# A change to a kernel

A Trainium2 kernel in raw Bass. Each change is traced through the code before it is run; then its result is given, and at the end why.

## The inputs

From the reference program:

~~~python
kernel_name = 'mk_xattn_seq_d2_seqx_r8_d16588'
_drawn_inputs = setup_inputs
def setup_inputs(seed: int=0):
    np.random.seed(seed)
    _w = jnp.asarray
    def _rec_inputs():
        import jax
        import jax.numpy as jnp
        _rk = jax.random.key(seed)
        x = -0.0002928 + 1 * jax.random.normal(jax.random.fold_in(_rk, 1), (8, 100, 128), jnp.float32)
        _lenS = 100 - jax.random.randint(jax.random.fold_in(_rk, 7), (8,), 0, max(1, 100 // 4) + 1, jnp.int32)
        _lenS2 = 1444 - jax.random.randint(jax.random.fold_in(_rk, 8), (8,), 0, max(1, 1444 // 4) + 1, jnp.int32)
        _ctx_1024P = jax.random.normal(jax.random.fold_in(_rk, 11), (8, 16, 128), jnp.float32)
        _ctx_1024c = jax.random.dirichlet(jax.random.fold_in(_rk, 511), 0.3 * jnp.ones((16,), jnp.float32), (8, 1444))
        _ctx_1024t = jnp.einsum('bsk,bkd->bsd', _ctx_1024c, _ctx_1024P)
        _ctx_1024t = _ctx_1024t * jax.lax.rsqrt(jnp.mean(jnp.square(_ctx_1024t)) + 1e-12) * 0.953939
        ctx_1024 = -1.39393e-06 + 0.999914 * (_ctx_1024t + 0.3 * jax.random.normal(jax.random.fold_in(_rk, 611), (8, 1444, 128), jnp.float32))
        return (x, ctx_1024)
    x, ctx_1024 = _rec_inputs()
    def _L0_xattn_setup():
        import jax, jax.numpy as jnp
        import numpy as np
        B, Q, KV = (2, 256, 256)
        D_MODEL = 128
        N_HEADS = 16
        D_KV = 64
        EPS = 1e-06
        key = jax.random.key(seed)
        ks = jax.random.split(key, 7)
        s = 0.02
        return {'hidden_states': jax.random.normal(ks[0], (B, Q, D_MODEL), jnp.float32), 'key_value_states': jax.random.normal(ks[1], (B, KV, D_MODEL), jnp.float32), 'wq': jax.random.normal(ks[2], (D_MODEL, N_HEADS * D_KV), jnp.float32) * s, 'wk': jax.random.normal(ks[3], (D_MODEL, N_HEADS * D_KV), jnp.float32) * s, 'wv': jax.random.normal(ks[4], (D_MODEL, N_HEADS * D_KV), jnp.float32) * s, 'wo': jax.random.normal(ks[5], (N_HEADS * D_KV, D_MODEL), jnp.float32) * s, 'norm_w': jnp.ones((D_MODEL,), jnp.float32)}
    _L0_xattn_all = _L0_xattn_setup()
    _L0_xattn_in = {k: v for k, v in _L0_xattn_all.items() if k in ('wq', 'wk', 'wv', 'wo', 'norm_w')}
    del _L0_xattn_all
    def _L1_xattn_setup():
        import jax, jax.numpy as jnp
        import numpy as np
        B, SR, SF, D = (8, 256, 256, 128)
        key = jax.random.key(seed)
        k1, k2 = jax.random.split(key)
        H_real = jax.random.normal(k1, (B, SR, D), dtype=jnp.float32)
        H_fake = jax.random.normal(k2, (B, SF, D), dtype=jnp.float32)
        return {'H_real': H_real, 'H_fake': H_fake}
    _L1_xattn_all = _L1_xattn_setup()
    _L1_xattn_in = {k: v for k, v in _L1_xattn_all.items() if k in ()}
    del _L1_xattn_all
    return {'x': x, 'ctx_1024': ctx_1024, 'L0_xattn_wq': _L0_xattn_in['wq'], 'L0_xattn_wk': _L0_xattn_in['wk'], 'L0_xattn_wv': _L0_xattn_in['wv'], 'L0_xattn_wo': _L0_xattn_in['wo'], 'L0_xattn_norm_w': _L0_xattn_in['norm_w']}
def setup_inputs(seed=0):
    import zlib
    import numpy as np
    out = dict(_drawn_inputs(seed))
    spreads = {'L0_xattn_norm_w': (1.0, 0.6)}
    factors = {'L0_xattn_wq': 2.854, 'L0_xattn_wk': 2.956}
    for name, (base, spread) in spreads.items():
        noise = np.random.default_rng([zlib.crc32(name.encode()), seed]).standard_normal(out[name].shape)
        drawn = base * np.exp(spread * noise) if base else spread * noise
        out[name] = jnp.asarray(drawn.astype(out[name].dtype))
    for name, factor in factors.items():
        out[name] = (out[name] * factor).astype(out[name].dtype)
    return out
~~~

## The kernel

This version passes the check below. Parts that the changes do not touch are left out, as marked.

~~~python
from contextlib import ExitStack
import concourse.bass as bass
from concourse import mybir
F32 = mybir.dt.float32
F32R = mybir.dt.float32r
ALU = mybir.AluOpType
ACT = mybir.ActivationFunctionType
AX = mybir.AxisListType
EPS = 1e-6
DH = 64
P = 128
QD = 32
def bass_two_cross_attentions(nc, x, ctx_in, wq, wk, wv, wo, norm_w, out):
    B, Q, D = x.shape
    S = ctx_in.shape[1]
    H = wq.shape[1] // DH
    HP = H // 2
    R = H * Q
    FULL = S // P
    TAIL = S - FULL * P
    TW = TAIL + 1
    MAIN = FULL * P
    SLOTS = FULL + 1
    RUN = SLOTS * QD
    assert D == P and 3 * TW <= P and R % 2 == 0 and B % 2 == 0 and R == 12 * P + 64 and Q > 96
    LATE = -1
    ITEMS = [0, 1, 2, 3, 4, 5, 6, 7, 8, 9, LATE, 12, 10, 11]
    STEPS = len(ITEMS)
    NG = STEPS // 2
    ODD = ITEMS.index(LATE) // 2
    CHUNKS = [(0, 512), (512, 512), (1024, S - 1024)]
    NC = len(CHUNKS)
    TURN_SLOTS = [(0, 4), (4, 4), (8, 3)]
    DMA_LAG, HI_LAG, LO_LAG, PV_LAG = 3, 5, 5, 7
    ACT_MOVES = [[(3, 1)], [(3, 2), (3, 3)]]
    LAST_ACT_MOVES = [(3, 3), (3, 2), (3, 0), (2, 3), (2, 2)]
    TOTAL = STEPS * B + 2 * ODD + PV_LAG + 2
    LAST_LATE = STEPS * B + ITEMS.index(LATE)
    def item_at(step):
        b, s = divmod(step, STEPS)
        if step < 0 or b > B:
            return None
        item = ITEMS[s]
        return item if (1 <= b if item == LATE else b < B) else None
    def rows(item):
        return Q if item == LATE else min(P, R - P * item)
    def quadrants(item):
        return 2 if rows(item) <= 2 * QD else 4
    UPTO = []
    for step in range(STEPS * (B + 1)):
        UPTO.append((UPTO[-1] if UPTO else 0) + (item_at(step) is not None))
    def upto(step):
        return 0 if step < 0 else UPTO[min(step, len(UPTO) - 1)]
    GROUPS = [(b, g) for b in range(B + 1) for g in range(NG)
              if item_at(STEPS * b + 2 * g) is not None or item_at(STEPS * b + 2 * g + 1) is not None]
    def group_at(step, lag):
        b, s = divmod(step - lag, STEPS)
        return ((b, s // 2) if (b, s // 2) in GROUPS else None), s % 2
    def number(group):
        return GROUPS.index(group)
    def tiles(group, piece):
        b, g = group
        there = [t for t in range(2) if item_at(STEPS * b + 2 * g + t) is not None
                 and quadrants(item_at(STEPS * b + 2 * g + t)) > 2 * piece]
        return (there[0], len(there)) if there else None
    END_PAIR, END_LATE = (B - 1, NG - 1), (B, ODD)
    BY_PE = [STEPS * (B - 1) + STEPS - 2, STEPS * (B - 1) + STEPS - 1, LAST_LATE]
    MOVED = [group for group in GROUPS if group not in (END_PAIR, END_LATE)]
    PIECES = [(group, piece) for group in MOVED for piece in range(2) if tiles(group, piece)]
    def act_moves(group, half):
        if group == (B - 1, ODD) and half == 1:
            return LAST_ACT_MOVES
        return ACT_MOVES[half]
    def blocked(step):
        return 2 * (upto(step) - len([t for t in BY_PE if t <= step]))
    def pieces_to(group, piece=1):
        return len([k for k in PIECES if k <= (group, piece)])
    def landed_value(group, piece):
        same = [k for k in MOVED if number(k) % 2 == number(group) % 2 and k <= group and tiles(k, piece)]
        return 16 * 8 * len(same)
    UNITS = []
    for b, g in GROUPS:
        if g != ODD:
            if (b, g) != END_PAIR:
                UNITS.append(("pair", b, g))
        else:
# ... lines 87 to 90 left out
            if b < B:
                UNITS.append(("last", b, g))
    def unit_no(unit):
        return UNITS.index(unit) + 1
    def normed_before(unit):
        return len([u for u in UNITS[:unit_no(unit)] if u[0] != "late"])
    def last_unit_no(group):
        b, g = group
        if g != ODD:
            return unit_no(("pair", b, g))
        return unit_no(("last", b, g)) if b < B else unit_no(("late", b - 1, g))
    def product_at(step):
        group, half = group_at(step, PV_LAG)
        if group is None:
            return None
        b, g = group
        if group == (B - 1, ODD):
            return ("pair",) + END_PAIR, half, 2
        if group == END_PAIR:
            return (("last", B - 1, ODD) if half else ("late", B - 2, ODD)), 0, 1
        if g != ODD:
            return ("pair", b, g), half, 2
        unit = ("late", b - 1, g) if half == 0 else ("last", b, g)
        return (unit, 0, 1) if unit in UNITS else None
    def finished_at(step):
        had = product_at(step - 1)
        return had[0] if had is not None and had[1] == had[2] - 1 else None
    OUT_HEADS = {(7, "A"): range(0, 16)}
    END_HEADS = {(2, "B"): range(0, 4), (3, "B"): range(4, 8), (5, "B"): range(8, 12), (6, "B"): range(12, 15),
                 (7, "A"): range(15, 16)}
    OUT_STEP = 7
    ROW_STEP = 8
    FIN_STEP = 4
    END_FIN_STEP, END_ROW_STEP = ITEMS.index(LATE), 11
    CTX_STEPS = [11, 12, 13]
    ODD_PAIRS = {(2, "A"): 0, (3, "A"): 1, (8, "B"): 2, (9, "A"): 3, (10, "A"): 4, (10, "B"): 5}
    FIRST_PAIRS = {1: 2, 2: 3, 5: 4, 6: 5, 8: 6, 10: 7}
    EVEN_PAIRS = {(1, "A"): 6, (3, "A"): 7}
    SPLIT_STEPS = [4, 5]
    SPLIT_SLOTS = [(0, 6), (6, 11)]
    LO_STEPS = [5, 6]
    CTX0_LO_STEPS = [1, 2]
    STACK_STEP = 4
    FOLD_STEP = 5
    LOAD_STEP = 7
    STORE_STEP = 5
    def folded_at(step):
        had = finished_at(step)
        return had[1] if had is not None and had[0] == "last" else None
    def bank_uses(step, place):
        b, s = divmod(step, STEPS)
# ... lines 142 to 157 left out
    USES = [use for step in range(TOTAL) for place in "AB" for use in bank_uses(step, place)]
    def uses_to(step, place):
        return len([use for t in range(step + 1) for q in "AB" if (t, q) <= (step, place) for use in bank_uses(t, q)])
    def use_no(use):
        return USES.index(use) + 1
    HI_USES = [use for use in USES if use[0] in ("pair", "ctx")]
    def hi_no(use):
        return HI_USES.index(use) + 1
    def head_cols(h):
        at = (h % 2) * HP + h // 2
        return slice(P * at, P * (at + 1))
    with ExitStack() as stack:
        def sb(name, shape, dt=F32):
            return stack.enter_context(nc.sbuf_tensor(name, shape, dt))
        def sem(name):
            return stack.enter_context(nc.semaphore(name))
# ... lines 174 to 209 left out
        with ExitStack() as early:
            def staged(name, shape):
                return early.enter_context(nc.sbuf_tensor(name, shape, F32))
# ... lines 213 to 225 left out
        LO_REGIONS = [0, 1, 3]
        HI_REGIONS = [2, 4]
        def lo_region(group):
            return LO_REGIONS[number(group) % 3]
        def hi_region(group):
            return HI_REGIONS[number(group) % 2]
        def ps(name, banks):
            return stack.enter_context(nc.psum_tensor(name, [P, banks, 512], F32))
        ps_s = ps("ps_s", 6)
        ps_o = ps("ps_o", 1)
        ps_m = ps("ps_m", 1)
        WQK_BANKS = [(0, ps_s[:, 0]), (2, ps_s[:, 2])]
        CTX0_BANKS = [ps_s[:, 4], ps_s[:, 5], ps_s[:, 3]]
        def fold_bank(b):
            return (ps_m[:, 0] if b < B - 1 else ps_s[:, 0])[:, 0:2 * QD]
        PAIR0_BANKS = [ps_m[:, 0], ps_o[:, 0]]
        WEIGHT_BANKS = [ps_s[:, 4], ps_s[:, 5]]
        EARLY = [(1, "A", "wqT", 1, ps_o), (1, "B", "wkT", 1, ps_o), (2, "A", "wqk", 1, ps_o), (2, "B", "wqk", 3, ps_o),
# ... lines 244 to 246 left out
        def early_no(what, i):
            return [use[2:4] for use in EARLY].index((what, i)) + 1
# ... lines 249 to 297 left out
        fold_made = sem("fold_made")
# ... lines 299 to 309 left out
        tail_masked = sem("tail_masked")
        o_normed = sem("o_normed")
        x1_hi_done = sem("x1_hi_done")
        x1_split = sem("x1_split")
        stored = sem("stored")
        def need(eng, semaphore, value):
            if value > 0:
                eng.wait_ge(semaphore, value)
        def of_pair(q, j):
            return q[:, :, 2 * Q * j:2 * Q * (j + 1)].rearrange("p a (h q) -> p h a q", h=2)
        def in_bank(bank):
            return bank[:, 0:4 * Q].rearrange("p (h a q) -> p h a q", h=2, a=2)
        def cT_main(cT, c):
            j0, nj = TURN_SLOTS[c]
            return cT[:, 0:MAIN].rearrange("p (b j i) -> p j b i", b=4, i=QD)[:, j0:j0 + nj]
        def ps_main(bank, c):
            return bank[:, 0:P * TURN_SLOTS[c][1]].rearrange("p (j b i) -> p j b i", b=4, i=QD)
        def cT_tail(cT):
            return cT[:, MAIN:S]
        def ps_tail(bank):
            return bank[:, P * TURN_SLOTS[NC - 1][1]:P * TURN_SLOTS[NC - 1][1] + TAIL]
        def score_tile(step, m):
            at = NC * (step % 2)
            return ps_s[0:m, at:at + NC, :].rearrange("p b n -> p (b n)")[:, 0:S]
        def move(group, a, k):
            t0, nt = tiles(group, a // 2)
            src = blocks[QD * a:QD * (a + 1), number(group) % 2, k, t0:t0 + nt, :, :]
            if group[1] == ODD:
                dst = turned_p[QD * k:QD * (k + 1), lo_region(group)].rearrange("p (t a) s j -> p t a (s j)", t=2)
                return (dst[:, t0:t0 + nt, a, :].bitcast(F32), src.rearrange("p t s j -> p t (s j)"))
            dst = turned_p[QD * k:QD * (k + 1), lo_region(group), 2 * a + t0:2 * a + t0 + nt, :, :]
            return dst.rearrange("p t s j -> p (t s j)").bitcast(F32), src.rearrange("p t s j -> p (t s j)")
        def of_piece(region, group, piece, n):
            t0, nt = tiles(group, piece)
            return turned_p[:, region].rearrange("p (a t) s j -> p a t (s j)", t=2)[
                :, 2 * piece:2 * piece + 2, t0:t0 + nt, 0:n]
        def of_late(region, piece, n):
            return turned_p[:, region, 2 * piece:2 * piece + 2].rearrange("p a s j -> p a (s j)")[:, :, 0:n]
        def last_landed(group):
            return turned_p[:, lo_region(group), 4:6, :, :]
        def last_rows(group, part):
            return turned_p[:, hi_region(group), 4:8].rearrange("p a s j -> p (a s j)")\
                .rearrange("p (s c a i) -> p c a s i", c=2, a=2, i=QD)[:, part]
        def last_slot(group, j, n):
            return turned_p[:, hi_region(group), 4:8].rearrange("p a s j -> p (a s j)")[:, P * j:P * j + n]
        PE_SLOTS = [(0, 4), (4, 8), (8, SLOTS)]
        def pe_region(group, rounded_part):
            if group == END_PAIR:
                q = q_hi if rounded_part else q_lo
                return q[:, :, :].rearrange("p a r -> p (a r)")[:, 0:2 * P * SLOTS]                    .rearrange("p (a s j) -> p a s j", a=8, j=QD)
            return turned_p[:, hi_region(group) if rounded_part else lo_region(group)]
        def pe_tile(group, rounded_part, t, j0, j1):
            if group == END_LATE:
                return pe_region(group, rounded_part)[:, 0:4, j0:j1, :]
            return pe_region(group, rounded_part)[:, t::2, j0:j1, :]
        def pe_bank(half, j0, j1):
            flat = ps_s[:, NC * half:NC * (half + 1), :].rearrange("p b n -> p (b n)")
            return flat[:, P * j0:P * j1].rearrange("p (s a j) -> p a s j", a=4, j=QD)
        block = stack.enter_context(nc.Block())
        @block.sync
        def _(sp):
            def load_ctx(b):
                main = ctx_in[b:b + 1, 0:MAIN, :].rearrange("a (p j) d -> p (a j) d", j=FULL)
                sp.dma_start(ctx_raw[:, 0:FULL, :], main).then_inc(ctx_loaded, 16)
                for k in range(3):
                    sp.dma_start(ctx_raw[k * TW:k * TW + TAIL, FULL, :], ctx_in[b, MAIN:S, :])\
                        .then_inc(ctx_loaded, 16)
# ... lines 377 to 387 left out
            def spread(group):
# ... lines 389 to 400 left out
                for a in range(4):
                    for k in range(4):
                        if tiles(group, a // 2) is not None and (a, k) not in others:
                            sp.dma_start(*move(group, a, k)).then_inc(landed[a // 2][n % 2], 16)
            for step in range(TOTAL):
# ... lines 406 to 424 left out
        def _(pool):
# ... lines 426 to 469 left out
            def split_tail(step):
                item = item_at(step)
                if item is None:
                    return
                m, k = rows(item), upto(step)
# ... lines 475 to 485 left out
            def take_remainder(group, piece):
                if group not in MOVED or tiles(group, piece) is None:
                    return
                pool.wait_ge(rounded, pieces_to(group, piece))
                if group[1] == ODD:
                    t0, nt = tiles(group, piece)
                    if t0 + nt == 2:
# ... lines 493 to 503 left out
            def ctx_lo(b, part):
                j0, j1 = SPLIT_SLOTS[part]
                pool.wait_ge(c_hi_done, 2 * b + part + 1)
                pool.tensor_tensor(c_lo[b % 2][:, j0:j1, :], ctx_raw[:, j0:j1, :],
                                   c_hi[b % 2][:, j0:j1, :].bitcast(F32), ALU.subtract).then_inc(c_lo_done, 1)
            for step in range(TOTAL):
# ... lines 510 to 516 left out
                if s == STACK_STEP and 1 <= b < B:
                    if b >= 2:
                        pool.wait_ge(product, unit_no(("late", b - 2, ODD)))
                    pool.wait_ge(ctx_loaded, 64 * (b + 1))
                    stack_tail(b)
# ... lines 522 to 528 left out
        def _(act):
            def copy_wqk(k):
                i, bank = WQK_BANKS[k]
                act.wait_ge(wqk_made, k + 1)
                act.activation(wqk[:, 512 * i:512 * (i + 1)], bank, ACT.Copy,
                               scale=norm_col[:, 0:1]).then_inc(wqk_ready, 1)
# ... lines 535 to 549 left out
            def round_ctx0(c):
                act.wait_ge(ctx0_turned, c + 1)
                t = act.activation(cT_main(cT_hi[0], c), ps_main(CTX0_BANKS[c], c), ACT.Copy)
                if c == NC - 1:
                    t = act.activation(cT_tail(cT_hi[0]), ps_tail(CTX0_BANKS[c]), ACT.Copy)
                t.then_inc(ctx0_hi, 1)
            def round_pair0(j):
                act.wait_ge(pair0_made, j + 1)
                act.activation(of_pair(q_hi, j), in_bank(PAIR0_BANKS[j]), ACT.Copy).then_inc(pair0_hi, 1)
# ... lines 559 to 590 left out
            def round_turned(group, t, half, c, count):
                j0, j1 = PE_SLOTS[c]
                act.wait_ge(pe_turned, count)
                act.activation(pe_tile(group, True, t, j0, j1), pe_bank(half, j0, j1), ACT.Copy).then_inc(pe_rounded, 1)
            def exponential_by_slot(step, m):
                s = step % STEPS
                scores_of = score_tile(step, m)
                act.activation(probs[step % 2][0:m, 0:MAIN].rearrange("p (j k i) -> p k j i", k=4, i=QD),
                               scores_of[:, 0:MAIN].rearrange("p (k j i) -> p k j i", k=4, i=QD), ACT.Exp,
                               bias=neg_max[0:m, s:s + 1], accum_out=sums[0:m, s:s + 1])
                act.activation(probs[step % 2][0:m, MAIN:S], scores_of[:, MAIN:S], ACT.Exp,
                               bias=neg_max[0:m, s:s + 1],
                               accum_out=tail_sums[0:m, s:s + 1]).then_inc(exped, 1)
# ... lines 604 to 620 left out
            def exponential(step):
                item = item_at(step)
                if item is None:
                    return
                m, s = rows(item), step % STEPS
# ... lines 626 to 637 left out
            def spread_one(group, half):
                if group not in MOVED or tiles(group, 1) is None:
                    return
                b, g = group
# ... lines 642 to 654 left out
            def round_piece(group, piece):
                if group not in MOVED or tiles(group, piece) is None:
                    return
                b, g = group
                n = number(group)
                act.wait_ge(landed[piece][n % 2], landed_value(group, piece))
                if n >= 2:
                    act.wait_ge(product, last_unit_no(GROUPS[n - 2]))
                if g == ODD:
                    t0, nt = tiles(group, piece)
                    if t0 + nt == 2:
# ... lines 666 to 674 left out
            def round_ctx(b, part):
                j0, j1 = SPLIT_SLOTS[part]
                act.activation(c_hi[b % 2][:, j0:j1, :], ctx_raw[:, j0:j1, :], ACT.Copy).then_inc(c_hi_done, 1)
            def copy_part(unit):
                what, b, g = unit
                first, w = {"pair": (2 * P, 2 * P), "late": (P, Q), "last": (D, D + 2 * QD)}[what]
                act.wait_ge(product, unit_no(unit))
                had = UNITS[unit_no(unit) - 2] if unit_no(unit) > 1 else None
                if had is not None and had[0] == "last":
                    act.wait_ge(o_normed, normed_before(had))
                act.activation(o_part[:, 0:w], ps_o[:, 0, first:first + w], ACT.Copy).then_inc(product_part, 1)
            for step in range(TOTAL):
# ... lines 687 to 691 left out
                if step - 1 in BY_PE[0:2]:
                    t = BY_PE.index(step - 1)
                    for c in range(len(PE_SLOTS)):
                        round_turned(END_PAIR, t, t, c, len(PE_SLOTS) * t + c + 1)
                unit = finished_at(step + 1)
                narrow = unit is not None and unit[0] == "last"
                if narrow:
                    copy_part(unit)
                exponential(step)
                if unit is not None and not narrow:
                    copy_part(unit)
                round_bank(step, "B")
                copy_early(step, "B")
                if step < 2:
                    round_ctx(0, step)
                if s in SPLIT_STEPS and 1 <= b < B:
                    if s == SPLIT_STEPS[0]:
                        act.wait_ge(ctx_loaded, 64 * (b + 1))
                        if b >= 2:
                            act.wait_ge(product, unit_no(("late", b - 2, ODD)))
                    round_ctx(b, SPLIT_STEPS.index(s))
        @block.vector
        def _(dve):
# ... lines 715 to 740 left out
            def lo_part(dst, src, hi):
                return dve.tensor_tensor(dst, src, hi.bitcast(F32), ALU.subtract)
            def ctx0_remainder(c):
                dve.wait_ge(ctx0_hi, c + 1)
                t = lo_part(cT_main(cT_lo[0], c), ps_main(CTX0_BANKS[c], c), cT_main(cT_hi[0], c))
                if c == NC - 1:
                    t = lo_part(cT_tail(cT_lo[0]), ps_tail(CTX0_BANKS[c]), cT_tail(cT_hi[0]))
                t.then_inc(ctx0_lo, 1)
            def pair0_remainder(j):
                dve.wait_ge(pair0_hi, j + 1)
                lo_part(of_pair(q_lo, j), in_bank(PAIR0_BANKS[j]), of_pair(q_hi, j)).then_inc(pair0_lo, 1)
            for c in range(NC):
                ctx0_remainder(c)
            for j in range(2):
                pair0_remainder(j)
            def read_bank(step, place, heads=False):
                for use in bank_uses(step, place):
                    what, bb, k = use
                    if (what == "out" and bb < B - 1) != heads:
                        continue
                    if what == "pair":
                        dve.wait_ge(bank_hi, hi_no(use))
                        lo_part(of_pair(q_lo, k), in_bank(ps_m[:, 0]), of_pair(q_hi, k)).then_inc(bank_read, 1)
                    elif what == "ctx":
                        dve.wait_ge(bank_hi, hi_no(use))
                        hi, lo = cT_hi[bb % 2], cT_lo[bb % 2]
                        t = lo_part(cT_main(lo, k), ps_main(ps_m[:, 0], k), cT_main(hi, k))
                        if k == NC - 1:
                            t = lo_part(cT_tail(lo), ps_tail(ps_m[:, 0]), cT_tail(hi))
                        t.then_inc(bank_read, 1)
                    elif what == "out":
                        dve.wait_ge(bank_made, use_no(use))
                        dve.wait_ge(early_read, early_no("x", 1))
                        if bb == B - 1:
                            dve.tensor_tensor(x1_hi[:, :], ps_m[:, 0, 0:Q], x_T[:, bb * Q:(bb + 1) * Q],
                                              ALU.add).then_inc(x1_hi_done, 1)
                        dve.tensor_tensor(x1_T[:, :], ps_m[:, 0, 0:Q], x_T[:, bb * Q:(bb + 1) * Q],
                                          ALU.add).then_inc(bank_read, 1)
                        if bb == B - 1:
                            dve.wait_ge(x1_hi_done, B)
                            dve.wait_ge(bank_read, use_no(use))
                            lo_part(x1_lo[:, :], x1_T[:, :], x1_hi[:, :]).then_inc(x1_split, 1)
                    elif what == "rows":
                        dve.wait_ge(bank_made, use_no(use))
                        dve.tensor_copy(x1_rows[0:Q, :], ps_m[0:Q, 0, 0:D]).then_inc(bank_read, 1)
                    elif what == "final":
                        dve.wait_ge(bank_made, use_no(use))
                        dve.wait_ge(late_inverted, bb + 1)
                        if bb:
                            dve.wait_ge(stored, 16 * bb)
                            dve.wait_ge(bank_read, use_no(("rows", bb, 0)))
                        dve.scalar_tensor_tensor(out=result[0:Q, :], in0=ps_m[0:Q, 0, 0:D],
                                                 scalar=late_rinv[0:Q, 0:1],
                                                 in1=x1_rows[0:Q, :], op0=ALU.mult, op1=ALU.add)\
                            .then_inc(bank_read, 1)
            def take_out(unit):
                what, b, g = unit
                dve_count = unit_no(unit)
                if what == "late":
                    dve.wait_ge(product_part, dve_count)
                    dve.tensor_tensor(late_T[:, :], ps_o[:, 0, 0:Q], o_part[:, 0:Q], ALU.add)\
                        .then_inc(product_out, 1)
                    return
                if g == 0 and b:
                    dve.wait_ge(bank_made, use_no(("out", b - 1, 0)))
                if what == "pair":
                    dve.wait_ge(product_part, dve_count)
                    r0 = P * ITEMS[2 * g]
                    a_by_t = [v.rearrange("p (a t j) -> p a t j", a=4, t=2)
                              for v in (ps_o[:, 0, 0:2 * P], o_part[:, :])]
                    dve.tensor_tensor(o_norm[:, r0:r0 + 2 * P].rearrange("p (t a j) -> p a t j", a=4, t=2), *a_by_t,
                                      ALU.mult).then_inc(o_normed, 1)
                else:
                    dve.wait_ge(product_part, dve_count)
                    dve.tensor_tensor(o_part[:, 0:D], ps_o[:, 0, 0:D], o_part[:, 0:D], ALU.add)\
                        .then_inc(narrow_raw, 1)
            def take_folded(b):
                w = 2 * QD
                dve.wait_ge(fold_made, b + 1)
                dve.tensor_tensor(o_norm[:, R - w:R], fold_bank(b), o_part[:, D:D + w], ALU.mult).then_inc(o_normed, 1)
            def maximum(step):
                item = item_at(step)
                if item is None:
                    return
                m, s = rows(item), step % STEPS
                if step == LAST_LATE:
                    for c, (c0, w) in enumerate(CHUNKS):
                        dve.wait_ge(chunk_scored, c + 1)
                        dve.tensor_reduce(piece_max[0:m, c:c + 1], score_tile(step, m)[:, c0:c0 + w], AX.X, ALU.max)\
                            .then_inc(chunk_maxed, 1)
                    dve.wait_ge(chunk_maxed, NC)
                    dve.tensor_reduce(neg_max[0:m, s:s + 1], piece_max[0:m, :], AX.X, ALU.max,
                                      negate=True).then_inc(maxed, 1)
                    return
                dve.wait_ge(scored, upto(step))
                dve.tensor_reduce(neg_max[0:m, s:s + 1], score_tile(step, m), AX.X, ALU.max,
                                  negate=True).then_inc(maxed, 1)
            def pe_lo(group, t, half, j0, j1, count):
                dve.wait_ge(pe_rounded, count)
                j1 = min(j1, FULL)
                lo_part(pe_tile(group, False, t, j0, j1), pe_bank(half, j0, j1), pe_tile(group, True, t, j0, j1))\
                    .then_inc(pe_remainder, 1)
            def turn_blocks(step):
                item = item_at(step)
                if item is None or step in BY_PE:
                    return
                b, s = divmod(step, STEPS)
                group, t = (b, s // 2), s % 2
                n = number(group)
                m = QD * quadrants(item)
                dst = blocks[0:m, n % 2, :, t, :, :].rearrange("p k s j -> p k (s j)")
                if n >= 2:
                    for piece in range(2):
                        if tiles(GROUPS[n - 2], piece) is not None:
                            dve.wait_ge(landed[piece][n % 2], landed_value(GROUPS[n - 2], piece))
                dve.wait_ge(exped, upto(step))
                dve.transpose(dst[:, :, 0:FULL * QD],
                              probs[step % 2][0:m, 0:MAIN].rearrange("p (k n) -> p k n", k=4))\
                    .then_inc(block_turned, 1)
                dve.wait_ge(tail_split, upto(step))
                dve.transpose(dst[:, :, FULL * QD:RUN], tails[step % 2][0:m, :].rearrange("p (k n) -> p k n", k=4))\
                    .then_inc(block_turned, 1)
            def invert(step):
                item = item_at(step)
                if item is None:
                    return
                m, s = rows(item), step % STEPS
                if step == LAST_LATE:
                    dve.wait_ge(exped, upto(step))
                    dve.reciprocal(late_rinv[0:m, :], sums[0:m, s:s + 1]).then_inc(late_inverted, 1)
                    return
                dve.wait_ge(exped, upto(step))
                if step in BY_PE:
                    dve.tensor_tensor(sums[0:m, s:s + 1], sums[0:m, s:s + 1], tail_sums[0:m, s:s + 1], ALU.add)\
                        .then_inc(sums_added, 1)
                    dve.wait_ge(sums_added, BY_PE.index(step) + 1)
                dve.reciprocal(probs[step % 2][0:m, S:S + 1], sums[0:m, s:s + 1]).then_inc(inverted, 1)
                if item == LATE:
                    dve.reciprocal(late_rinv[0:m, :], sums[0:m, s:s + 1]).then_inc(late_inverted, 1)
            for step in range(TOTAL):
                b, s = divmod(step, STEPS)
                if step and step - 1 != LAST_LATE:
                    invert(step - 1)
                maximum(step)
                if folded_at(step) is not None:
                    take_folded(folded_at(step))
                read_bank(step, "A")
                unit = finished_at(step + 1)
                narrow = unit is not None and unit[0] == "last"
                if step - 1 in BY_PE[0:2]:
                    t = BY_PE.index(step - 1)
                    for c in range(len(PE_SLOTS)):
                        pe_lo(END_PAIR, t, t, *PE_SLOTS[c], len(PE_SLOTS) * t + c + 1)
                elif step - 1 == LAST_LATE:
                    for c in range(len(PE_SLOTS)):
                        pe_lo(END_LATE, 0, 1, *PE_SLOTS[c], len(PE_SLOTS) * 2 + c + 1)
                elif step:
                    if narrow:
                        take_out(unit)
                    turn_blocks(step - 1)
                read_bank(step, "A", heads=True)
                if unit is not None and not narrow:
                    take_out(unit)
                read_bank(step, "B")
                if step - 1 == LAST_LATE:
                    invert(step - 1)
        @block.tensor
        def _(pe):
            pe.wait_ge(ident_ready, 1)
            def keep_busy(bank, count):
                for _ in range(count):
                    pe.transpose(bank[:, 0:P], ident[:, :], ident[:, :])
            keep_busy(ps_m[:, 0], 22)
            def turn_weights(dst, src, half, done):
                for j in range(4):
                    g = 4 * half + j
                    t = pe.transpose(dst[:, P * j:P * (j + 1)], src[:, P * g:P * (g + 1)], ident[:, :])
                t.then_inc(done, 1)
            def make_wqk(i, bank, done):
                for j in range(4):
                    h = 2 * (4 * (i % 2) + j) + i // 2
                    at = slice(DH * (h % 2), DH * (h % 2) + DH)
                    blk = slice(P * (h // 2), P * (h // 2) + P)
                    t = pe.matmul(bank[:, P * j:P * (j + 1)], wqT[at, blk], wkT[at, blk],
                                  start=True, stop=True)
                t.then_inc(done, 1)
            def turn_x(src, half, dst, done):
                for j in range(4):
                    t = pe.transpose(dst[:, Q * j:Q * (j + 1)], src[0:Q, 4 * half + j, :], ident[0:Q, 0:Q])
                t.then_inc(done, 1)
            def make_pair(even, j, bank):
                for i in range(2):
                    t = pe.matmul(bank[:, 2 * Q * i:2 * Q * (i + 1)], wqk[:, head_cols(2 * j + i)],
                                  xn_T[:, Q * even:Q * (even + 2)], start=True, stop=True)
                return t
            pe.wait_ge(wq_loaded[0], 16)
            turn_weights(WEIGHT_BANKS[0], wq_sb, 0, wT_turned)
            pe.wait_ge(wk_loaded[0], 16)
            turn_weights(WEIGHT_BANKS[1], wk_sb, 0, wT_turned)
            keep_busy(ps_m[:, 0], 4)
            pe.wait_ge(wqT_copied, 1)
            pe.wait_ge(wkT_copied, 1)
            for i, bank in WQK_BANKS:
                make_wqk(i, bank, wqk_made)
            pe.wait_ge(xn_ready, 4)
            turn_x(xn_rows, 0, ps_o[:, 0], xn_turned)
            def turn_ctx(dst, c):
                j0, nj = TURN_SLOTS[c]
                for j in range(j0, j0 + nj):
                    t = pe.transpose(dst[:, P * (j - j0):P * (j - j0 + 1)], ctx_raw[:, j, :], ident[:, :])
                if c == NC - 1:
                    t = pe.transpose(ps_tail(dst), ctx_raw[0:TAIL, FULL, :], ident[0:TAIL, 0:TAIL])
                return t
            pe.wait_ge(ctx_loaded, 64)
            for c in range(NC):
                turn_ctx(CTX0_BANKS[c], c).then_inc(ctx0_turned, 1)
            pe.wait_ge(wqk_ready, 2)
            pe.wait_ge(xnT_copied, 1)
            for j in range(2):
                make_pair(0, j, PAIR0_BANKS[j]).then_inc(pair0_made, 1)
            keep_busy(ps_s[:, 1], 6)
            FILLERS = {("wkT", 1): 14, ("wqk", 3): 5, ("wvo", 0): 3, ("wvo", 1): 5}
            def early(step, place):
                for n, use in enumerate(EARLY):
                    if use[0:2] != (step, place):
                        continue
                    what, i, bank = use[2:]
                    if (what, i) in FILLERS:
                        need(pe, exped, upto(step - 1))
                        keep_busy(ps_s[:, NC * ((step + 1) % 2)], FILLERS[what, i])
                    same = [k for k in range(n) if EARLY[k][4] is bank]
                    if same:
                        pe.wait_ge(early_read, same[-1] + 1)
                    elif bank is ps_o:
                        pe.wait_ge(pair0_lo, 2)
                    else:
                        pe.wait_ge(bank_read, use_no(("pair", 0, 3)))
                    if what == "wqT":
                        pe.wait_ge(wq_loaded[i], 16)
                        turn_weights(bank[:, 0], wq_sb, i, early_made)
                    elif what == "wkT":
                        pe.wait_ge(wk_loaded[i], 16)
                        turn_weights(bank[:, 0], wk_sb, i, early_made)
                    elif what == "wvT":
                        pe.wait_ge(wvo_loaded, 32)
                        turn_weights(bank[:, 0], wv_sb, i, early_made)
                    elif what == "wqk":
                        make_wqk(i, bank[:, 0], early_made)
                    elif what == "xn":
                        pe.wait_ge(xn_ready, B)
                        turn_x(xn_rows, i, bank[:, 0], early_made)
                    elif what == "x":
                        turn_x(x_rows, i, bank[:, 0], early_made)
                    elif what == "wvo":
                        pe.wait_ge(early_read, early_no("wvT", 1))
                        for j in range(4):
                            h = 2 * (4 * (i % 2) + j) + i // 2
                            at = slice(DH * (h % 2), DH * (h % 2) + DH)
                            t = pe.matmul(bank[:, 0, P * j:P * (j + 1)], wvT[at, P * (h // 2):P * (h // 2) + P],
                                          wo_sb[at, h // 2, :], start=True, stop=True)
                        t.then_inc(early_made, 1)
            def scores(step):
                item = item_at(step)
                if item is None:
                    return
                b, s = divmod(step, STEPS)
                m = rows(item)
                need(pe, exped, upto(step - 2))
                if item == LATE:
                    pe.wait_ge(x1_hi_done, b)
                    a_hi, a_lo = x1_hi[:, :], x1_lo[:, :]
                    cp = (b - 1) % 2
                else:
                    even, pair = b - b % 2, -(-(P * item + m) // (2 * Q)) - 1
                    if even == 0 and pair < 2:
                        pe.wait_ge(pair0_lo, pair + 1)
                    else:
                        pe.wait_ge(bank_read, use_no(("pair", even, pair)))
                    a_hi, a_lo = [q[:, b % 2, P * item:P * item + m] for q in (q_hi, q_lo)]
                    cp = b % 2
                    if s == 0 and b:
                        pe.wait_ge(bank_read, use_no(("ctx", b, NC - 1)))
                for c, (c0, w) in enumerate(CHUNKS):
                    if step == 0:
                        pe.wait_ge(ctx0_lo, c + 1)
                    dst = ps_s[0:m, NC * (step % 2) + c, 0:w]
                    pe.matmul(dst, a_hi, cT_hi[cp][:, c0:c0 + w], start=True, stop=False)
                    pe.matmul(dst, a_hi, cT_lo[cp][:, c0:c0 + w], start=False, stop=False)
                    if item == LATE and c == 0:
                        pe.wait_ge(x1_split, b)
                    t = pe.matmul(dst, a_lo, cT_hi[cp][:, c0:c0 + w], start=False, stop=True)
                    if step == LAST_LATE:
                        t.then_inc(chunk_scored, 1)
                if step != LAST_LATE:
                    t.then_inc(scored, 1)
            def bank_free(use):
                need(pe, bank_read, use_no(use) - 1)
            def write_bank(step, place):
                b, s = divmod(step, STEPS)
                for use in bank_uses(step, place):
                    what, bb, k = use
                    if what == "pair":
                        bank_free(use)
                        if bb == 0 and k == 2:
                            pe.wait_ge(pair0_lo, 1)
                        if bb == 0 and k == 4:
                            pe.wait_ge(early_read, early_no("x", 1))
                        make_pair(bb, k, ps_m[:, 0]).then_inc(bank_made, 1)
                    elif what == "ctx":
                        bank_free(use)
                        if k == 0:
                            pe.wait_ge(ctx_loaded, 64 * (bb + 1))
                        turn_ctx(ps_m[:, 0], k).then_inc(bank_made, 1)
                    elif what == "rows":
                        bank_free(use)
                        pe.transpose(ps_m[0:Q, 0, 0:D], x1_T[:, :], ident[:, :]).then_inc(bank_made, 1)
                    elif what == "final":
                        bank_free(use)
                        pe.wait_ge(product_out, unit_no(("late", bb, ODD)) - normed_before(("late", bb, ODD)))
                        pe.transpose(ps_m[0:Q, 0, 0:D], late_T[:, :], ident[:, :]).then_inc(bank_made, 1)
                heads = (END_HEADS if b == B else OUT_HEADS).get((s, place))
                if heads and 1 <= b <= B:
                    use = ("out", b - 1, 0)
                    if heads[0] == 0:
                        bank_free(use)
                    pe.wait_ge(o_normed, normed_for(b - 1, heads[-1]))
                    for h in heads:
                        t = pe.matmul(ps_m[:, 0, 0:Q], wvo[:, head_cols(h)], o_norm[:, Q * h:Q * (h + 1)],
                                      start=(h == 0), stop=(h == H - 1))
                    if heads[-1] == H - 1:
                        t.then_inc(bank_made, 1)
            def normed_for(b, h):
                last = (Q * (h + 1) - 1) // P
                units = [("last", b, ODD)] if last == ITEMS[2 * ODD + 1] else []
                for g in range(NG):
                    if g != ODD and ITEMS[2 * g] <= last:
                        units.append(("pair", b, g))
                return max(normed_before(unit) for unit in units)
            def out_waits(unit):
                i = UNITS.index(unit)
                if i == 0:
                    pe.wait_ge(early_read, len(EARLY))
                    pe.wait_ge(ones_ready, 1)
                    return
                had = UNITS[i - 1]
                if had[0] == "late":
                    pe.wait_ge(product_out, unit_no(had) - normed_before(had))
                elif had[0] == "last":
                    pe.wait_ge(narrow_raw, had[1] + 1)
                else:
                    pe.wait_ge(o_normed, normed_before(had))
            def products(step):
                had = product_at(step)
                if had is None:
                    return
                unit, part, parts = had
                what, bb, g = unit
                group = (bb + 1, g) if what == "late" else (bb, g)
                cp = bb % 2
                lo, hi = lo_region(group), hi_region(group)
                todo = []
                if what == "pair":
                    dst = ps_o[:, 0, 0:2 * P]
                    p_hi, p_lo = [pe_region(group, part) for part in (True, False)]
                    for j in range(FULL):
                        todo += [(dst, c_hi[cp][:, j, :], p_hi[:, :, j, :]),
                                 (dst, c_lo[cp][:, j, :], p_hi[:, :, j, :]),
                                 (dst, c_hi[cp][:, j, :], p_lo[:, :, j, :])]
                    todo.append((dst, c_hi[cp][:, FULL, :], p_hi[:, :, FULL, :]))
                    rinv = (ps_o[:, 0, 2 * P:4 * P], rinv_ones[:, :], p_hi[:, :, FULL, :])
                elif what == "late":
                    both, own = ps_o[:, 0, 0:2 * P], ps_o[:, 0, 0:P] if hi < lo else ps_o[:, 0, P:2 * P]
                    at, by = min(hi, lo), abs(hi - lo)
                    for j in range(FULL):
                        todo += [(both, c_hi[cp][:, j, :], turned_p[:, at:at + by + 1:by, 0:4, j, :]),
                                 (own, c_lo[cp][:, j, :], turned_p[:, hi, 0:4, j, :])]
                    todo.append((own, c_hi[cp][:, FULL, :], turned_p[:, hi, 0:4, FULL, :]))
                else:
                    for j in range(FULL):
                        todo.append((ps_o[:, 0, 0:2 * D], last_slot(group, j, P), c_both[cp][:, j:j + SLOTS + 1:SLOTS, :]))
                    todo.insert(FULL - 1, (ps_o[0:2 * QD, 0, 0:D], last_slot(group, FULL, 2 * QD), c_hi[cp][:, FULL, :]))
                    rinv = (ps_o[:, 0, 2 * D:2 * D + 2 * QD], rinv_ones[:, :], last_slot(group, FULL, 2 * QD))
                cut = [len(todo) * k // parts for k in range(parts + 1)]
                if part == 0:
                    if group in MOVED:
                        pe.wait_ge(remainder, pieces_to(group))
                    elif group == END_PAIR:
                        pe.wait_ge(pe_remainder, 2 * len(PE_SLOTS))
                    out_waits(unit)
                    if g == 0:
                        pe.wait_ge(c_lo_done, 2 * (bb + 1))
                        pe.wait_ge(stack_steps, 3 * (bb + 1))
                    if what != "late":
                        pe.matmul(*rinv, start=True, stop=True)
                for i in range(cut[part], cut[part + 1]):
                    if group == END_LATE and i % 8 == 0:
                        pe.wait_ge(pe_remainder, 2 * len(PE_SLOTS) + 1 + i // 8)
                    t = pe.matmul(*todo[i], start=(i == 0), stop=(i == len(todo) - 1))
                if part == parts - 1:
                    t.then_inc(product, 1)
            def fold_last(step):
                b = folded_at(step)
                if b is None:
                    return
                if b < B - 1:
                    need(pe, bank_read, uses_to(step, "A"))
                pe.wait_ge(narrow_raw, b + 1)
                pe.wait_ge(ones_ready, 2)
                pe.matmul(fold_bank(b), o_part[:, 0:D], fold[:, :], start=True, stop=True).then_inc(fold_made, 1)
            def turn_slots(step, half, c):
                for j in range(*PE_SLOTS[c]):
                    if j == FULL:
                        pe.wait_ge(tail_split, upto(step))
                        rows_of_slot = tails[step % 2][:, :]
                    else:
                        rows_of_slot = probs[step % 2][:, P * j:P * (j + 1)]
                    t = pe.transpose(ps_s[:, NC * half + c, P * (j % 4):P * (j % 4 + 1)], rows_of_slot, ident[:, :])
                t.then_inc(pe_turned, 1)
            def turn_pair_tile(t):
                pe.wait_ge(exped, upto(BY_PE[t]))
                for c in range(len(PE_SLOTS)):
                    turn_slots(BY_PE[t], t, c)
            def turn_late():
                pe.wait_ge(pe_remainder, 2 * len(PE_SLOTS))
                for c in range(len(PE_SLOTS)):
                    pe.wait_ge(piece_exped, c + 1 + (c > 0))
                    turn_slots(LAST_LATE, 1, c)
            for step in range(TOTAL):
# ... lines 1169 to 1189 left out
_INS = ['x', 'ctx_1024', 'L0_xattn_wq', 'L0_xattn_wk', 'L0_xattn_wv', 'L0_xattn_wo', 'L0_xattn_norm_w']
_OUTS = [((8, 100, 128), 'float32')]
def kernel(**inputs):
# ... lines 1193 to 1198 left out
    for name in _INS:
        a = _np.ascontiguousarray(inputs[name])
        arrays[f"in_{name}_dram"] = a
        args.append(nc.dram_tensor(f"in_{name}_dram", a.shape, _mybir.dt.from_np(a.dtype), kind="ExternalInput").ap())
    for i, (shape, dtype) in enumerate(_OUTS):
        dt = _mybir.dt.from_np(_np.dtype(dtype))
        args.append(nc.dram_tensor(f"out_{i}_dram", shape, dt, kind="ExternalOutput").ap())
# ... lines 1206 to 1209 left out
~~~

## The check

Each version is built for the chip and then run in the instruction-level simulator with its race detector on. The run must end, and the outputs must be finite and agree with the reference within bounds. A version can fail by a data race, a semaphore race, a deadlock, NaN or inf, wrong values, a read of memory that it has not written, or a refusal by the build. The simulator fills memory that was never written with NaN and refuses most reads of bytes that still belong to an earlier tile.

## Change 1, to the kernel above

~~~diff
--- before.py
+++ after.py
@@ -1063,8 +1063,9 @@
                     use = ("out", b - 1, 0)
                     if heads[0] == 0:
                         bank_free(use)
-                    pe.wait_ge(o_normed, normed_for(b - 1, heads[-1]))
                     for h in heads:
+                        if h == heads[0] or normed_for(b - 1, h) > normed_for(b - 1, h - 1):
+                            pe.wait_ge(o_normed, normed_for(b - 1, h))
                         t = pe.matmul(ps_m[:, 0, 0:Q], wvo[:, head_cols(h)], o_norm[:, Q * h:Q * (h + 1)],
                                       start=(h == 0), stop=(h == H - 1))
                     if heads[-1] == H - 1:
~~~

### Trace

1. The single hunk in `write_bank` removes `pe.wait_ge(o_normed, normed_for(b - 1, heads[-1]))` from before the head loop. It puts a wait inside the loop, at the first head and wherever `normed_for` rises. It touches semaphore `o_normed`, reads of `o_norm`, writes of `ps_m[:, 0, 0:Q]`, and the index `h - 1`.

2. Index and thresholds. For `h == heads[0]` the `or` short-circuits, so `normed_for(b - 1, -1)` is never evaluated. With Q = 100 and P = 128: h=0 gives last=0, pair g=0. h=2 gives 299//128=2, pair g=1. h=5 gives 599//128=4, g=2. h=7 gives 799//128=6, g=3. h=10 gives 1099//128=8, g=4. h=11 gives 9, still g=4. h=12 gives 1299//128=10, g=6. h=14 gives 11. h=15 gives 1599//128=12, which adds `("last", b, ODD)`.

3. Is each read of `o_norm` covered? The set of units grows with h and the function is a max, so thresholds never fall. Head 15 reads columns 1500..1599, tiles 11 and 12. For b < B-1 the last unit precedes pair g=6 in UNITS, so the g=6 threshold covers both. For b = B-1 `product_at` runs the end pair before the last unit, so the threshold rises at h=15, and there `heads[0]` is 15 anyway. The operand reads are covered.

4. Deadlock? Every new threshold is at most the old one for the same list of heads. No wait is stricter, so no cycle is added.

5. What else did the removed wait order? `fold_bank(b)` is `ps_m[:, 0]` for b < B-1, columns 0:64. For unit `("last", b, ODD)`, `product_at` needs step-7 = 14b+11, so step = 14(b+1)+4, and `folded_at` is true at 14(b+1)+5. There PE issues `pe.matmul(fold_bank(b), ...)` with `fold_made`, and VectorE runs `take_folded`, reading `fold_bank(b)` and then doing `.then_inc(o_normed, 1)`. That read increments no `bank_read`.

6. The next heads are `OUT_HEADS` (7, "A"), all sixteen, at step 14(b+1)+7. Head 0 writes `ps_m[:, 0, 0:100]` with `start=True`, overlapping columns 0:64 of the fold. Previously PE first waited for the g=6 count, which follows the fold's own increment. Now heads 0 to 11 wait only up to pair g=4, counts reached before the fold was taken.

7. Does `bank_free(use)` order it? It asks `bank_read >= use_no(use) - 1`. `fold_last` itself already waited for `uses_to(step, "A")`. The printed step constants put final at 4, rows at 8, ctx at 11 to 13, the odd pairs at 2, 3, 8, 9, 10, the even pairs at 1 and 3; 5 and 6 appear in `FIRST_PAIRS`, whose names and the b=0 handling of pairs 2 and 4 suggest batch 0 only. `bank_uses` is partly left out, so this is read from the constants: no bank read after the fold seems to stand before the out use.

8. Does the score chain order it? `scores` at step 7 waits for `exped` up to step 5. The exponential of step 5 follows `maximum(5)`, which VectorE issues before `take_folded` of step 5. So it does not cover the fold read. ScalarE's `copy_part` for pair g=6 waits for the last unit's `o_normed`, but it is issued at step 6 after `exponential(6)`, whose `exped` PE needs only at step 8.

9. Do the products order it? Pair g=6 has parts at steps 5 and 6. Its `out_waits` sees a last unit and waits only for `narrow_raw`, incremented before the fold is taken. At step 7 the next pair, g=0, waits for `o_normed` of pair g=6, which would cover the fold if issued before the heads. PE's step loop is left out. VectorE reads the "A" banks, heads included, before it takes the wide unit finished in that step, which points to place "A" coming before `products`, but does not prove it.

10. Consequence. PE's write of head 0 and VectorE's read in `take_folded` touch the same bank, quadrants and columns. The Trainium skill's PSUM page says engines must be semaphore-guarded by bank × quadrant, and that a TensorE write meeting a VectorE read is a collision. PE queue order puts head 0 after the fold matmul, but says nothing about VectorE's read.

11. Elsewhere: in batch B, the last fold goes to `ps_s[:, 0]`, so the split `END_HEADS` do not meet it. Accumulation flags stay h==0 and h==H-1, and no other matmul enters between heads of one list.

12. Weighing: operand reads and progress are sound. The lost order between `take_folded` of batches 0 to B-2 and head 0 in the same `ps_m` bank is the fault found; only an unseen placement of `products` before place "A" would close it. The forecast is a data race on `ps_m`.

Verdict before the run: it fails with a data race (chance of passing: 22 in 100).

### Result

The version failed with a data race.

~~~text
PsumBankConflict: PSUM bank conflict (core 0): PE WRITE(ps_m) and the earlier DVE READ(ps_m) both use PSUM bank 7, partitions 0-31, and nothing orders them: the earlier instruction is DVE instruction #112 and engine PE is only synchronized with DVE instructions through #111.
Prior Instruction I-3434 : DVE TensorTensor wait:S[fold_made]>=1 out=[dt.float32@o_norm_set+1536:[[1600, 128], [1, 64]]] in=[dt.float32@ps_m_set:[[512, 128], [1, 64]], dt.float32@o_part_set+128:[[256, 128], [1, 64]]] op=AluOpType.mult  update:S[o_normed]++1
Current Instruction I-5405 :  PE Matmult wait:S[o_normed]>=1 out=[dt.float32@ps_m_set:[[512, 128], [1, 100]]] in=[dt.float32@o_norm_set:[[1600, 128], [1, 100]], dt.float32@wvo_set:[[2048, 128], [1, 128]]] start_tensor_calc=True stop_tensor_calc=False tile_size=(128, 128) tile_position=(0, 0) 
~~~

## Trying a fix

Step 10 found it: I-3434 is `take_folded` reading `ps_m` (64 columns, DVE #112), and I-5405 is head 0 overwriting it after `o_normed` >= 1, synchronized only through #111. Head 0 needs the fold's own count, which `bank_read` never carries.

~~~diff
--- before.py
+++ after.py
@@ -1064,4 +1064,6 @@
                     if heads[0] == 0:
                         bank_free(use)
+                        if b < B:
+                            pe.wait_ge(o_normed, normed_before(("last", b - 1, ODD)))
                     for h in heads:
                         if h == heads[0] or normed_for(b - 1, h) > normed_for(b - 1, h - 1):
~~~

The added count includes the increment of `take_folded` itself, so head 0 follows its read. It is one below the pair g=6 count that the original waited for, so it adds no deadlock, and heads 12 to 15 keep their later wait. Batch B is exempt because its fold uses `ps_s`. The remaining risk is another reader of the bank in left-out lines, which looks small since `bank_free` still stands. Chance of passing: 93 in 100.

The patched version passed the check.

The patched version passed, so the reported conflict on `ps_m` is gone; it was not run on a chip. This is a cure: head 0 now follows the fold's read. The start of heads 0 to 11 before the fold is given up for batches 0 to B-2, where the bank forbids it, but they can still start before pair g=6 is normed. The forecast leaves other readers in left-out lines open; the check reported none.

## Why change 1 failed

The rule is the one of the Trainium skill's PSUM page: engines must be ordered per bank and quadrant. Before the change the single wait at head 15's threshold, 7 for batch 0, also counted the fold's increment, the sixth, and so freed the bank. By that page an overlap on a chip raises a collision and spoils the read. An early head 0 would also overwrite the fold. No run on a chip is shown.

The trace in hindsight. The forecast was right, by the right cause. Steps 5 and 6 decided it, and both hold. Recounted for batch 0, the thresholds of the change are 1 at head 0, 5 at heads 10 and 11, and 7 from head 12. The patched version raises the wait at head 0 to 6. Step 7 rested on the left-out part of `bank_uses` and step 9 on PE's left-out step loop; the message settles both doubts, since it finds nothing that orders the pair.

To carry over. When one wait before a loop is split into smaller waits per operand, check what else the old count ordered, above all another engine's last read of the PSUM bank that the loop's first matmul overwrites.
